# Transformer layers with line-memory gating, self and cross attention, FFN and experts

A Trainium2 kernel in raw Bass, and a series of changes to it. Each change is traced through the code, then its result is given.

The kernel runs a stack of transformer layers on one core: gated projections, grouped self and cross attention, a quantised feed-forward part, a wide attention and a mixture of experts, in a loop over the batch. Matmuls and transposes go through PSUM banks, most of them handed out by `Ring` objects, `act` and `dve` empty the banks, `pool` takes part of the elementwise work and `sp` issues the loads. Each engine has a semaphore that its instructions raise by one; `after` waits for a `Token`, `now` names the present count, `back(n)` names an earlier one, and `own` makes an engine wait for its own instruction. Within attention, the first pass for the next head group is cut into `side` pieces that `some_side` issues between the score matmuls of the present group. Phases that reuse the shared area are separated by `nc.all_engine_barrier()`.

## The inputs

The reference program's inputs, by name, type and shape:

~~~text
x: float32 [4, 1024, 256]
ctx_1024: float32 [4, 154, 256]
L0_attn_qkv_w: float32 [256, 768]
L0_attn_qkv_b: float32 [768]
L0_attn_w1_write: float32 [256, 64]
L0_attn_w2_write: float32 [256, 64]
L0_attn_w1_read: float32 [256, 64]
L0_attn_w2_read: float32 [256, 64]
L0_attn_kv_geo_w: float32 [256, 512]
L0_attn_out_w: float32 [256, 256]
L0_attn_out_b: float32 [256]
L0_attn_kv_gate: float32 []
L0_attn_mem_scale: float32 [16]
L0_attn_decay_logits: float32 [16]
L0_xattn_Wq: float32 [256, 256]
L0_xattn_bq: float32 [256]
L0_xattn_Wk: float32 [256, 256]
L0_xattn_bk: float32 [256]
L0_xattn_Wv: float32 [256, 256]
L0_xattn_bv: float32 [256]
L0_xattn_Wo: float32 [256, 256]
L0_xattn_bo: float32 [256]
L0_ffn_w1: float32 [1024, 256]
L0_ffn_conv_w: float32 [1024, 1, 3]
L0_ffn_conv_b: float32 [1024]
L0_ffn_w2: float32 [256, 1024]
L1_attn_w_in: float32 [768, 256]
L1_attn_b_in: float32 [768]
L1_attn_w_out: float32 [256, 256]
L1_attn_b_out: float32 [256]
L1_xattn_Wq: float32 [256, 256]
L1_xattn_bq: float32 [256]
L1_xattn_Wk: float32 [256, 256]
L1_xattn_bk: float32 [256]
L1_xattn_Wv: float32 [256, 256]
L1_xattn_bv: float32 [256]
L1_ffn_router_w: float32 [16, 256]
L1_ffn_router_bias: float32 [16]
L1_ffn_up_proj: float32 [16, 256, 128]
L1_ffn_gate_proj: float32 [16, 256, 128]
L1_ffn_down_proj: float32 [16, 128, 256]
L1_ffn_sh_gate: float32 [256, 256]
L1_ffn_sh_up: float32 [256, 256]
L1_ffn_sh_down: float32 [256, 256]
~~~

## The kernel

This version passes the check below. Parts that the changes do not touch are left out, as marked.

~~~python
import math
from contextlib import ExitStack, contextmanager
from itertools import zip_longest
import numpy as np
import concourse.bass as bass
import concourse.mybir as mybir
F32 = mybir.dt.float32
BF16 = mybir.dt.bfloat16
U32 = mybir.dt.uint32
ALU = mybir.AluOpType
ACT = mybir.ActivationFunctionType
AX = mybir.AxisListType
P = 128
B, T, D, S = 4, 1024, 256, 154
NT = T // P
KD = D // P
H, DH = 16, 16
HG = 4
NG = H // HG
GW = HG * DH
HP = P // HG
HALF = 512
PARTS = 6
NR = PARTS * DH
NM = 3
HID = 1024
NH = HID // P
NE, ED = 16, 128
PAIRS = 21
CR = 7 * H
CTX = (128, S - 128)
FULL = (128,) * NT
ROUND = 12582912.0
LN_EPS = 1e-5
NEG = -1e30
J_SIGN = (1.0, -1.0, 1.0, 1.0, -1.0, 1.0)
class Token:
    def __init__(self, sem, count, loops):
        self.sem, self.count, self.loops = sem, count, loops
class Counts:
    def __init__(self, nc, per_trip):
        self.nc, self.per_trip = nc, per_trip
        self.count, self.loops, self.made, self.waited = {}, (), 0, {}
    def add(self, sem, n):
        self.count[sem] = self.count.get(sem, 0) + n
        return Token(sem, self.count[sem], self.loops)
    @contextmanager
    def loop(self, trips):
# ... lines 49 to 59 left out
        for s in self.count:
            self.count[s] = before.get(s, 0) + trips * each.get(s.name, 0)
    def wait(self, engine, who, token):
        assert self.loops[:len(token.loops)] == token.loops, "a token of a loop that has ended"
        key = (who, token.sem.name)
        if key in self.waited and self.waited[key] >= (len(token.loops), token.count):
            return
        self.waited[key] = (len(token.loops), token.count)
        value = token.count
        for i, number in token.loops:
# ... lines 70 to 77 left out
        def restart():
            self.nc.all_engine_barrier()
            for e, sems in engines:
                for s in sems:
                    e.sem_clear(s)
            self.nc.all_engine_barrier()
            self.count, self.waited = {}, {}
            for e, sems in engines[:-1]:
                e.sem_inc(sems[0], 1)
                self.add(sems[0], 1)
# ... lines 88 to 91 left out
class Engine:
    def __init__(self, counts, engine, sem):
        self.counts, self.engine, self.sem = counts, engine, sem
        engine.sem_inc(sem, 1)
        counts.add(sem, 1)
    def after(self, *tokens):
        for t in tokens:
            if t is not None:
                self.counts.wait(self.engine, self.sem.name, t)
    def done(self, instruction):
        instruction.then_inc(self.sem, 1)
        return self.counts.add(self.sem, 1)
    def now(self):
        return self.counts.add(self.sem, 0)
    def back(self, n):
        t = self.now()
        return Token(t.sem, t.count - n, t.loops)
    def own(self, instruction):
        t = self.done(instruction)
        self.after(t)
        return t
class Ring:
    def __init__(self, n, width=1, first=0):
        self.n, self.width, self.first, self.at, self.free = n, width, first, 0, [None] * n
    def take(self, engine):
        slot = self.at % self.n
        self.at += 1
        if self.free[slot] is not None:
            engine.after(self.free[slot])
        self.free[slot] = None
        return slot
    def release(self, slot, token):
        self.free[slot] = token
    def place(self, slot):
        return self.first + slot * self.width
class Area:
    def __init__(self, whole, words):
        self.whole, self.words, self.at = whole, words, 0
    def reset(self):
        self.at = 0
    def take(self, *shape, dtype=F32):
# ... lines 133 to 143 left out
        return v.rearrange(f"p ({' '.join(names)}) -> p {' '.join(names)}", **sizes)
def spread(ap, axis, n):
    v = ap.unsqueeze(axis)
    shape = list(v.shape)
    shape[axis] = n
    return v.broadcast_to(shape)
def widen(ap, n):
    shape = list(ap.shape)
    shape[-1] = n
    return ap.broadcast_to(shape)
def build_program(nc, io, per_trip):
    c = Counts(nc, per_trip)
    ctx = ExitStack()
    with ctx:
        sem = lambda name: ctx.enter_context(nc.semaphore(name))
        sb = lambda name, *shape, dtype=F32: ctx.enter_context(nc.sbuf_tensor(name, [P, *shape], dtype))
# ... lines 160 to 169 left out
        owned = [(e.engine, (e.sem,)) for e in (pe, act, dve, pool, ready)] + \
            [(sp, (sem_x, sem_row, *sem_expert, sem_comb, sem_out))]
        def load(dst, src, s):
            sp.dma_start(dst, src).then_inc(s, 16)
            return c.add(s, 16)
        def sp_after(*tokens):
            for t in tokens:
                c.wait(sp, "sp", t)
        psum = ctx.enter_context(nc.psum_tensor("psum", [P, 8, HALF], F32))
# ... lines 179 to 201 left out
        def phase():
            nc.all_engine_barrier()
            area.reset()
# ... lines 205 to 236 left out
        def square_root(v, n, eps, at):
            s0, s1, s2 = (small[:, at + j * n:at + (j + 1) * n] for j in range(3))
            t = dve.own(nc.vector.tensor_scalar(s2, v, eps, None, ALU.add))
            act.after(t)
            t = act.done(nc.scalar.activation(s0, s2, ACT.Sqrt))
            dve.after(t)
            dve.own(nc.vector.tensor_scalar(s0, s0, 1e-18, None, ALU.max))
            dve.own(nc.vector.reciprocal(s1, s0))
            dve.own(nc.vector.tensor_tensor(s1, s1, s2, ALU.mult))
            dve.own(nc.vector.tensor_tensor(s0, s0, s1, ALU.add))
            dve.own(nc.vector.tensor_scalar(s0, s0, 0.5, None, ALU.mult))
            return s0
        def layer_norm():
# ... lines 250 to 260 left out
            return [dve.done(nc.vector.tensor_scalar(xn[:, i, :], x[:, i, :], mv[:, 2 * i:2 * i + 1],
                                                     rstd[:, i:i + 1], ALU.subtract, ALU.mult))
                    for i in range(NT)]
        def turn_xn(ready):
            for j in range(NT // 2):
                pe.after(ready[2 * j + 1])
# ... lines 267 to 276 left out
        def norm_phase():
            turn_xn(layer_norm())
            phase()
        def x_tile(i, k):
            return xT[:, k, 1 + P * i:1 + P * (i + 1)]
        def ctx_tile(i, k):
            return ctxT[:, k, P * i:P * i + CTX[i]]
        def project(out, tile, rows, w, ready=None):
            for k in range(KD):
                ins = nc.tensor.matmul(out, tile(k), w[:, k, :], start=(k == 0), stop=(k == KD - 1))
            return pe.done(ins)
        def add_bias(dst, src, bias, token, ring, slot):
            dve.after(token)
            t = dve.done(nc.vector.tensor_tensor(dst, src, bias, ALU.add))
            ring.release(slot, t)
            return t
        def attention(q_all, k_all, v_all, keys, causal, oT):
# ... lines 294 to 299 left out
            V = area.take(ns, HG, HP)
# ... lines 301 to 303 left out
            idle = xn[:, :, :].rearrange("p i d -> p (i d)").rearrange("p (four i d) -> p four i d", four=4, i=NT)
            tops = small[:, 0:2 * HG * NT].rearrange("p (h i two) -> p h i two", h=HG, two=2)
            top, top_rest = small[:, 64:96], small[:, 96:128]
            top_bf = small[:, 128:128 + 48].bitcast(BF16).rearrange("p (a b) -> p a b", b=NM)
            pool.own(nc.gpsimd.memset(kT[NR:rows, :, :], 1.0))
            pool.own(nc.gpsimd.memset(V, 1.0))
            dve.own(nc.vector.memset(small[:, 0:2 * HG * NT], -3e38))
            def split(e, g, by=None):
                eng, ops = (dve, nc.vector) if (by or (dve, pool)[e]) is dve else (pool, nc.gpsimd)
                src, n = ((q_all, NT), (k_all, ns))[e]
                flat, r = (idle[:, 2 * e + j, 0:n, :].rearrange("p i (h d) -> p (i h) d", d=DH) for j in range(2))
                part = parts[e][:, 0:n * HG]
                high, mid, last = ((0, 1, 2), (3, 4), 5) if e == 0 else ((0, 3, 5), (1, 4), 2)
                turned = pe.now()
                def step(op, *args):
                    def run():
                        eng.after(eng.now(), turned)
                        eng.done(op(*args))
                    return run
                at = lambda j: part[:, :, j, :]
                copy, minus = ops.tensor_copy, ops.tensor_tensor
                return [step(copy, idle[:, 2 * e, 0:n, :], src[:, :, bass.ds(g * GW, GW)]),
                        step(copy, at(high[0]), flat),
                        step(minus, r, flat, at(high[0]), ALU.subtract),
                        step(copy, at(mid[0]), r),
                        step(minus, at(last), r, at(mid[0]), ALU.subtract),
                        step(copy, at(high[1]), at(high[0])),
                        step(copy, at(high[2]), at(high[0])),
                        step(copy, at(mid[1]), at(mid[0]))]
            def first_pass(following, cut_keys=None):
                ring = Ring(3, first=4)
                turned, last = {}, {}
                cut, copied = (dve.now(), cut_keys or pool.now()), ready.now()
                def turn(e, h):
                    sizes = FULL if e == 0 else keys
                    pe.after(cut[e])
                    slot = ring.take(pe)
                    dst = bank(ring.place(slot)).bitcast(BF16)
                    for i, size in enumerate(sizes):
                        src = parts[e][0:size, i * HG + h].rearrange("p a b -> p (a b)")
                        ins = nc.tensor.transpose(dst[0:NR, i * P:i * P + size], src, ident_bf[0:size, 0:size])
                    act.after(pe.done(ins), copied)
                    turned[h] = act.done(nc.scalar.copy(ahead[e][0:NR, h, 0:sum(sizes)], dst[0:NR, 0:sum(sizes)]))
                    ring.release(slot, turned[h])
                def largest(h, tiles, part, s0, n):
                    slot = ring.take(pe)
                    pe.after(turned[h])
                    whole = bank(ring.place(slot))[:, 0:len(tiles) * n].rearrange("p (a n) -> p a n", n=n)
                    for a, i in enumerate(tiles):
                        dst = whole[:, a]
                        masked = causal and P * i < nk and s0 <= P * i < s0 + n
                        ins = nc.tensor.matmul(dst, ahead[0][0:NR, h, i * P:(i + 1) * P],
                                               ahead[1][0:NR, h, s0:s0 + n],
                                               start=True, stop=not masked, skip_group_check=True)
                        if masked:
                            ins = nc.tensor.matmul(dst[:, P * i - s0:n], ident_bf[:, :], tri_bf[:, 0:s0 + n - P * i],
                                                   start=False, stop=True, skip_group_check=True)
                    dve.after(pe.done(ins))
                    t = dve.done(nc.vector.tensor_reduce(tops[:, h, tiles[0]:tiles[-1] + 1, part], whole, AX.X, ALU.max))
                    ring.release(slot, t)
                    last[h] = t
# ... lines 365 to 377 left out
                def turn_top(h):
                    pe.after(last[h])
                    slot = ring.take(pe)
                    dst = bank(ring.place(slot)).bitcast(BF16)
                    for i in range(NT):
                        ins = nc.tensor.transpose(dst[NR:rows, i * P:(i + 1) * P], top_bf[:, h * NT + i, :], ident_bf[:, :])
                    act.after(pe.done(ins))
                    to = qT if h == HG - 1 else ahead[0]
                    ring.release(slot, act.done(nc.scalar.copy(to[NR:rows, h, :], dst[NR:rows, 0:T])))
                def split_keys():
                    for run in split(1, following):
                        run()
                pieces = [(turn, 0, 0), (turn, 1, 0)]
                for h in range(HG):
# ... lines 392 to 400 left out
                    if h:
                        extra += [(negate, h - 1, stage) for stage in range(5)] + [None, (turn_top, h - 1)]
                    if h == HG - 1 and following is not None:
                        queries = [(run,) for run in split(0, following)]
                        extra = [(split_keys,)] + [p for pair in zip_longest(extra, queries) for p in pair]
                    at = 0
                    for j, unit in enumerate(units):
                        pieces.append(unit)
                        upto = max(-(-len(extra) * (j + 1) // len(units)), min(len(extra), j + 1))
                        pieces += [p for p in extra[at:upto] if p]
                        at = upto
                return pieces, [(negate, HG - 1, stage) for stage in range(5)] + [(turn_top, HG - 1)]
            def finish(tail, scored):
                def bring(e, heads, r):
                    dve.after(scored, filled)
                    ready.done(nc.vector.tensor_copy((qT, kT)[e][0:r, heads, :], ahead[e][0:r, heads, :]))
                filled = act.now()
                act.after(scored)
                brings = [(1, slice(0, 2), NR), (1, slice(2, 4), NR), (0, slice(0, 2), rows), (0, slice(2, 3), rows),
                          (0, slice(3, 4), NR)]
                for (piece, *args), b in zip_longest(tail, brings):
                    piece(*args)
                    if b:
                        bring(*b)
            def group(g, more):
                valued, divided = pe.now(), dve.now()
                act.after(divided)
                pool.after(valued)
                v_ready = pool.own(nc.gpsimd.tensor_copy(
                    V[:, :, :, 0:DH], v_all[:, :, bass.ds(g * GW, GW)].rearrange("p i (h d) -> p i h d", d=DH)))
                act.after(valued)
                pe.after(ready.now(), act.now())
                side, tail = first_pass((g + 2) % NG) if more else ([], [])
                pending = []
                acc, acc_free = bank(7), [act.now()]
                scores, prob = Ring(2, 2), Ring(4)
                steps = [(half, s) for half in range(2) for s in range(ns) if not causal or P * s < HALF * (half + 1)]
                def score(half, s, between):
                    end = HALF * (half + 1)
                    t0 = max(HALF * half, P * s) if causal else HALF * half
                    n, size, out = end - t0, keys[s], []
                    for hp in range(2):
                        slot = scores.take(pe)
                        at = scores.place(slot)
                        for a in range(2):
                            h = 2 * hp + a
                            masked = causal and t0 == P * s
                            ins = nc.tensor.matmul(bank(at + a)[0:size, 0:n], kT[0:rows, h, P * s:P * s + size],
                                                   qT[0:rows, h, t0:end], start=True, stop=not masked,
                                                   skip_group_check=True)
                            if masked:
                                w = min(P, n)
                                ins = nc.tensor.matmul(bank(at + a)[0:size, 0:w], tri_bf[:, 0:size], ident_bf[:, 0:w],
                                                       start=False, stop=True, skip_group_check=True)
                        t = pe.done(ins)
                        ps = prob.take(act)
                        act.after(t)
                        t = act.done(nc.scalar.activation(probs[0:size, ps, :, 0:n], banks(at, 2)[0:size, :, 0:n],
                                                          ACT.Exp, scale=DH ** -0.5))
                        scores.release(slot, t)
                        out.append((ps, t))
                        between()
                    return t0 - HALF * half, n, size, out
                def values(half, s, t0, n, size, out):
                    last = steps[-1] == (half, s) or steps[steps.index((half, s)) + 1][0] != half
                    pe.after(*(t for _, t in out), v_ready)
                    if s == 0:
                        pe.after(acc_free[0])
                    for h in range(HG):
                        ps = out[h // 2][0]
                        ins = nc.tensor.matmul(acc[HP * h:HP * (h + 1), t0:t0 + n], V[0:size, s, h, :],
                                               probs[0:size, ps, h % 2, 0:n], start=(s == 0), stop=last,
                                               skip_group_check=True)
                    t = pe.done(ins)
                    for ps, _ in out:
                        prob.release(ps, t)
                    if last:
                        act.after(t)
                        acc_free[0] = t = act.done(nc.scalar.copy(kept[:, half], acc))
                        sums = low_turned.rearrange("p (n c) -> p n c", c=32)[:, :, DH]
                        inverse = small[:, 192:192 + HALF // 32]
                        dst = oT[:, bass.ds(g, 1), HALF * half:HALF * (half + 1)].rearrange("p a t -> p (a t)")
                        stages = [(nc.vector.transpose, low_turned, kept[:, half]), (nc.vector.reciprocal, inverse, sums),
                                  (nc.vector.transpose, low.rearrange("p (n c) -> p n c", c=32), spread(inverse, 2, 32)),
                                  (nc.vector.tensor_tensor, dst, kept[:, half], low, ALU.mult)]
                        def run(stage, t=t, stages=stages):
                            op, *args = stages[stage]
                            dve.after(t, dve.now())
                            dve.done(op(*args))
                        pending.extend((run, k) for k in range(4))
                places = 4 * len(steps) - 3
                run = [0, 0]
                def some_side():
                    run[0] += 1
                    upto = min(len(side), -(-len(side) * run[0] // places))
                    for piece, *args in side[run[1]:upto]:
                        piece(*args)
                    run[1] = upto
                    if pending:
                        piece, arg = pending.pop(0)
                        piece(arg)
                waiting = score(*steps[0], lambda: None)
                for j, step in enumerate(steps):
                    if j + 1 < len(steps):
                        following = score(*steps[j + 1], some_side)
                        scored = pe.now()
                    some_side()
                    if j == len(steps) - 1:
                        assert run[1] == len(side)
                        if more:
                            finish(tail[:-1], scored)
                        values(*step, *waiting)
                        if more:
                            act.after(scored)
                            piece, *args = tail[-1]
                            piece(*args)
                    else:
                        values(*step, *waiting)
                        some_side()
                    waiting = following
                for piece, arg in pending:
                    piece(arg)
            for e in (1, 0):
                for run in split(e, 0, by=dve):
                    run()
            side, tail = first_pass(1, dve.now())
            for piece, *args in side:
                piece(*args)
            finish(tail, pe.now())
            pe.after(pool.now())
            with c.loop(NG - 1) as g:
# ... lines 532 to 534 left out
        def out_project(oT, w, bias):
            ring = Ring(8)
            for i in range(NT):
                slot = ring.take(pe)
                for g in range(NG):
                    ins = nc.tensor.matmul(bank(slot)[:, 0:D], oT[:, g, P * i:P * (i + 1)], w[:, g, :],
                                           start=(g == 0), stop=(g == NG - 1))
                dve.after(pe.done(ins))
                dve.own(nc.vector.tensor_tensor(x[:, i, :], x[:, i, :], bank(slot)[:, 0:D], ALU.add))
                t = dve.done(nc.vector.tensor_tensor(x[:, i, :], x[:, i, :], bias[:, :], ALU.add))
                ring.release(slot, t)
            phase()
        def gated_projections(qkv):
            lines = xn[:, :, :]
            fresh = area.take(NT, 2 * D)
            proj, evacuated = Ring(4), {}
            def project_tile(i):
                for w0, w1, weights, dst in ((0, D, resident["qkv"], qkv), (D, 3 * D, resident["qkv"], qkv),
                                             (0, 2 * D, resident["kv_geo"], fresh)):
                    slot = proj.take(pe)
                    t = project(bank(slot)[:, 0:w1 - w0], lambda k: x_tile(i, k), P, weights[:, :, w0:w1])
                    act.after(t)
                    evacuated[i] = act.done(nc.scalar.copy(dst[:, i, w0:w1], bank(slot)[:, 0:w1 - w0]))
                    proj.release(slot, evacuated[i])
                pool.after(evacuated[i])
                pool.done(nc.gpsimd.tensor_tensor(qkv[:, i, :], qkv[:, i, :], resident["qkv_b"][:, :], ALU.add))
            for i in range(NT):
                at = bank(4 + i // 2)[:, 256 * (i % 2):256 * (i % 2 + 1)]
                for k in range(KD):
                    nc.tensor.matmul(at[:, 0:64], xT[:, k, P * i:P * (i + 1)], resident["geo"][:, k, 0:64],
                                     start=(k == 0), stop=(k == KD - 1))
                for k in range(KD):
                    ins = nc.tensor.matmul(at[:, 64:256], x_tile(i, k), resident["geo"][:, k, 64:256],
                                           start=(k == 0), stop=(k == KD - 1))
                if i % 2:
                    act.after(pe.done(ins))
                    copied = act.done(nc.scalar.copy(lines[:, i - 1:i + 1, :].rearrange("p a c -> p (a c)"), bank(4 + i // 2)))
            dve.after(copied)
            for i in range(0, 2):
                project_tile(i)
            pts = lines.rearrange("p i (w r) -> p (i w) r", w=2).rearrange("p n (two c h) -> p n two c h", two=2, c=4)
            one, two = pts[:, :, 0], pts[:, :, 1]
            LN_pair = area.take(2, 2 * NT, 6 * H)
            L, N = (LN_pair[:, a].rearrange("p n (k h) -> p n k h", k=6) for a in range(2))
            LN = area.take(2 * NT, 6, H)
            for i, (k0, n) in enumerate(((0, 3), (3, 2), (5, 1))):
                dve.done(nc.vector.tensor_tensor(L[:, :, k0:k0 + n, :], spread(one[:, :, i, :], 2, n),
                                                 two[:, :, i + 1:4, :], ALU.mult))
                t = dve.done(nc.vector.tensor_tensor(N[:, :, k0:k0 + n, :], one[:, :, i + 1:4, :],
                                                     spread(two[:, :, i, :], 2, n), ALU.mult))
            dve.after(t)
            flat = lambda v: v.rearrange("p a b c -> p (a b c)")
            dve.own(nc.vector.tensor_tensor(flat(L), flat(L), flat(N), ALU.subtract))
            dve.own(nc.vector.tensor_tensor(flat(N), flat(L), flat(L), ALU.mult))
            n2, s0, s1, rn = (area.take(2 * NT * H) for _ in range(4))
            dve.own(nc.vector.tensor_reduce(n2.rearrange("p (a h) -> p a h", h=H), N.rearrange("p a k h -> p a h k"),
                                            AX.X, ALU.add))
            act.after(dve.now())
            dve.after(act.done(nc.scalar.activation(s0, n2, ACT.Sqrt)))
            for i in range(2, NT - 2):
                project_tile(i)
            dve.own(nc.vector.tensor_scalar(s0, s0, 1e-18, None, ALU.max))
            dve.own(nc.vector.reciprocal(s1, s0))
            dve.own(nc.vector.tensor_tensor(s1, s1, n2, ALU.mult))
            dve.own(nc.vector.tensor_tensor(s0, s0, s1, ALU.add))
            dve.own(nc.vector.tensor_scalar(s0, s0, 0.5, 1e-12, ALU.mult, ALU.max))
            dve.own(nc.vector.reciprocal(rn, s0))
            by = lambda v, w: v.rearrange("p (i w) k h -> p i w k h", w=2)[:, :, w]
            rnv = rn.rearrange("p (i w h) -> p i w h", w=2, h=H)
            for k in range(6):
                dve.done(nc.vector.tensor_tensor(by(LN, 0)[:, :, k, :], by(L, 0)[:, :, 5 - k, :], rnv[:, :, 0, :], ALU.mult))
                t = dve.done(nc.vector.scalar_tensor_tensor(out=by(LN, 1)[:, :, k, :], in0=by(L, 1)[:, :, k, :],
                                                            scalar=J_SIGN[k], in1=rnv[:, :, 1, :],
# ... lines 608 to 611 left out
            for p in range(6):
                n = 6 - p
                t = dve.done(nc.vector.tensor_tensor(prods[:, :, s:s + n, :], spread(LN[:, :, p, :], 2, n),
                                                     LN[:, :, p:6, :], ALU.mult))
                s += n
# ... lines 617 to 621 left out
            for w in range(2):
                for q in range(3):
                    slot = ring.take(pe)
                    dst = banks(ring.place(slot), 2).rearrange("p a b -> p (a b)")
                    for i in range(NT):
                        ins = nc.tensor.transpose(dst[0:CR, P * i:P * (i + 1)],
                                                  flat_prods[:, 2 * i + w, q * CR:(q + 1) * CR], ident[:, :])
                    act.after(pe.done(ins))
                    got[w, q] = act.done(nc.scalar.copy(turned[0:CR, w, q, :], dst[0:CR, :]))
                    ring.release(slot, got[w, q])
            for i in range(NT - 2, NT):
                project_tile(i)
            state = LN_pair.rearrange("p a n k -> p (a n k)")[:, 0:3 * T].rearrange("p (q t) -> p q t", q=3)
            for q in range(3):
                dve.after(got[0, q])
                t = dve.done(nc.vector.tensor_tensor_scan(state[0:CR, q, :], widen(decay[0:CR, :], T),
                                                          turned[0:CR, 0, q, :], 0.0, ALU.mult, ALU.add))
            dve.after(t, got[1, 2])
            read = turned[0:CR, 1]
            dve.done(nc.vector.memset(read[:, :, 0:1], 0.0))
            t = dve.done(nc.vector.tensor_tensor(read[:, :, 1:T], read[:, :, 1:T], state[0:CR, :, 0:T - 1], ALU.mult))
            pe.after(t, act.now())
            for i in range(NT):
                for q in range(3):
                    ins = nc.tensor.matmul(bank(4)[:, H * i:H * (i + 1)], turned[0:CR, 1, q, P * i:P * (i + 1)],
                                           resident["pair_sum"][0:CR, q, :], start=(q == 0), stop=(q == 2))
            dve.after(pe.done(ins))
            t = dve.own(nc.vector.tensor_tensor(gate[:, :, :], bank(4)[:, 0:H * NT].rearrange("p (i h) -> p i h", h=H),
                                                spread(mem_decay[:, :], 1, NT), ALU.mult))
            act.after(t)
            dve.after(act.done(nc.scalar.activation(gate[:, :, :], gate[:, :, :], ACT.Sigmoid)))
            t = dve.own(nc.vector.tensor_scalar(gate[:, :, :], gate[:, :, :], resident["kv_gate"][:, 0:1], None, ALU.mult))
            biased = pool.now()
            for eng, ops, i0, i1 in ((pool, nc.gpsimd, 6, NT), (dve, nc.vector, 0, 3), (dve, nc.vector, 3, 6)):
                eng.after(t, act.now(), biased)
                for a in range(2):
                    part = fresh[:, i0:i1, D * a:D * (a + 1)].rearrange("p i (h d) -> p i h d", h=H)
                    eng.done(ops.tensor_tensor(part, part, spread(gate[:, i0:i1, :], 3, DH), ALU.mult))
                eng.after(eng.now())
                eng.done(ops.tensor_tensor(qkv[:, i0:i1, D:3 * D], qkv[:, i0:i1, D:3 * D], fresh[:, i0:i1, :], ALU.add))
            nc.all_engine_barrier()
        def column_to_rows(columns, dst):
            diag = area.take(NT, P)
            for i in range(NT):
                t = dve.done(nc.vector.tensor_scalar(diag[:, i, :], ident[:, :], columns[:, i:i + 1], None, ALU.mult))
            pe.after(t)
            for i in range(NT):
                ins = nc.tensor.matmul(banks(6, 2).rearrange("p a b -> p (a b)")[:, P * i:P * (i + 1)], ones[:, :],
                                       diag[:, i, :], start=True, stop=True)
            t = pe.done(ins)
            act.after(t)
            return act.done(nc.scalar.copy(dst, banks(6, 2).rearrange("p a b -> p (a b)")))
        def quantiser(top, inverse, scale, w_inverse):
            dve.own(nc.vector.tensor_scalar(top, top, 1e-5, None, ALU.max))
            dve.own(nc.vector.reciprocal(scale, top))
            dve.own(nc.vector.tensor_scalar(scale, scale, 127.0, None, ALU.mult))
            dve.own(nc.vector.tensor_scalar(inverse, top, 1.0 / 127.0, w_inverse, ALU.mult, ALU.mult))
# ... lines 679 to 723 left out
            def convolve(m):
                dve.after(middle[m])
                dve.own(nc.vector.scalar_tensor_tensor(out=conv[:, m, :], in0=hid[:, m, 0:T], scalar=w[:, m, 0:1],
                                                       in1=conv[:, m, :], op0=ALU.mult, op1=ALU.add))
                t = dve.done(nc.vector.scalar_tensor_tensor(out=conv[:, m, :], in0=hid[:, m, 2:2 + T], scalar=w[:, m, 2:3],
                                                            in1=conv[:, m, :], op0=ALU.mult, op1=ALU.add))
                act.after(t)
                act.own(nc.scalar.activation(conv[:, m, :], conv[:, m, :], ACT.Silu))
                filled[m] = act.done(nc.scalar.activation(hid[:, m, 0:T], conv[:, m, :], ACT.Abs))
            def raise_top(m):
                dve.after(filled[m], dve.now())
                return dve.done(nc.vector.tensor_tensor(hi, hi, hid[:, m, 0:T], ALU.max))
# ... lines 736 to 772 left out
        def wide_attention():
# ... lines 774 to 800 left out
            E = area.take(2, S)
            ET = area.take(2, 2, P)
# ... lines 803 to 832 left out
        def experts(b):
# ... lines 834 to 842 left out
            hid_free = [None, None]
            waiting = []
            def load_weights(parity, e):
                wg, wu, wd, _ = sets[parity]
                s = sem_expert[parity]
                load(wg, io["w_gate"][bass.ds(e, 1)].rearrange("a k p e -> p (a k) e"), s)
                load(wu, io["w_up"][bass.ds(e, 1)].rearrange("a k p e -> p (a k) e"), s)
                load(wd, io["w_down"][bass.ds(e, 1)].rearrange("a p d -> p (a d)"), s)
            def load_row(parity, e):
                return load(sets[parity][3], io["combine"][bass.ds(e, 1), :].broadcast_to([P, T]), sem_expert[parity])
            def down():
                if not waiting:
                    return
                half, wd, ready, first, last = waiting.pop()
                pe.after(ready)
                for i in range(4):
                    tile = 4 * half + i
                    ins = nc.tensor.matmul(out[:, tile, :], hid[:, half, P * i:P * (i + 1)], wd,
                                           start=(first and tile % 2 == 0), stop=last, skip_group_check=True)
                hid_free[half] = pe.done(ins)
            def unit(half, weights, weight, ready, first=False, last=False):
                wg, wu, wd = weights
                slot = pair.take(pe)
# ... lines 866 to 880 left out
                if weight is not None:
                    dve.after(ready)
                    t = dve.done(nc.vector.tensor_tensor(hid[:, half, :], hid[:, half, :],
                                                         weight[:, HALF * half:HALF * (half + 1)], ALU.mult))
                waiting.append((half, wd, t, first, last))
            act_free = [None, None]
            shared = [(resident["sh_gate"][:, :, ED * j:ED * (j + 1)], resident["sh_up"][:, :, ED * j:ED * (j + 1)],
# ... lines 888 to 930 left out
            load_row(1, 1)
            def expert(parity, ready, replace=None):
                for half in range(2):
                    unit(half, sets[parity][0:3], sets[parity][3], ready)
                    if half == 0 and replace is not None:
                        sp_after(pe.now())
                        load_weights(1 - parity, replace)
                        ready_next = load_row(1 - parity, replace)
                return ready_next if replace is not None else None
            def units_before():
                hid_free[:] = [pe.now()] * 2
                act_free[:] = pair.free = [dve.back(2)] * 2
                half, wd, _, first, last = waiting.pop()
                waiting.append((half, wd, dve.now(), first, last))
            expert(0, ready)
            with c.loop(NE // 2 - 1) as j:
# ... lines 947 to 962 left out
        with c.fresh_loop(B, owned) as b:
# ... lines 964 to 980 left out
            area.at = mark
            oT = area.take(NG, T)
            attention(qkv[:, :, 0:D], qkv[:, :, D:2 * D], qkv[:, :, 2 * D:3 * D], FULL, True, oT)
            out_project(oT, resident["out0"], resident["out0_b"])
            norm_phase()
            oT = area.take(NG, T)
            q = area.take(NT, D)
            kv = area.take(2, 2 * D)
            mark = area.at
            ring = Ring(8)
            kraw, qraw, t1, t2 = area.take(2, D), area.take(NT, D), area.take(NT * H, 8), area.take(NT * H, 8)
            for i in range(NT):
                slot = ring.take(pe)
                t = project(bank(slot)[:, 0:D], lambda k: x_tile(i, k), P, resident["cross_q"])
                add_bias(qraw[:, i, :], bank(slot)[:, 0:D], resident["cross_qb"][:, :], t, ring, slot)
            for i, n in enumerate(CTX):
                slot = ring.take(pe)
                t = project(bank(slot)[0:n, :], lambda k: ctx_tile(i, k), n, resident["cross_kv"])
                add_bias(kraw[0:n, i, :], bank(slot)[0:n, 0:D], resident["cross_kvb"][0:n, 0:D], t, ring, slot)
                dve.after(add_bias(kv[0:n, i, D:2 * D], bank(slot)[0:n, D:2 * D], resident["cross_kvb"][0:n, D:2 * D], t, ring, slot))
            def rotate(dst, src, i, n):
                even = lambda v, o: v.rearrange("p (h f two) -> p two h f", f=8, two=2)[:, o]
                xe, xo = even(src[0:n, i, :], 0), even(src[0:n, i, :], 1)
                cos = spread(resident["cos"][0:n, i, :], 1, H)
                sin = spread(resident["sin"][0:n, i, :], 1, H)
                a1, a2 = t1[0:n, 0:H, :], t2[0:n, 0:H, :]
                for o, (u, v, op) in enumerate(((cos, sin, ALU.subtract), (sin, cos, ALU.add))):
                    dve.done(nc.vector.tensor_tensor(a1, xe, u, ALU.mult))
                    dve.own(nc.vector.tensor_tensor(a2, xo, v, ALU.mult))
                    dve.own(nc.vector.tensor_tensor(even(dst, o), a1, a2, op))
            for i in range(NT):
                rotate(q[:, i, :], qraw, i, P)
            for i, n in enumerate(CTX):
                rotate(kv[0:n, i, 0:D], kraw, i, n)
            nc.all_engine_barrier()
            area.at = mark
            attention(q, kv[:, :, 0:D], kv[:, :, D:2 * D], CTX, True, oT)
            out_project(oT, resident["cross_o"], resident["cross_ob"])
            bit_ffn()
            norm_phase()
            qkv = area.take(NT, 3 * D)
            oT = area.take(NG, T)
            mark = area.at
            ring = Ring(8)
            for i in range(NT):
                for a, w in ((0, D), (D, 2 * D)):
                    slot = ring.take(pe)
                    t = project(bank(slot)[:, 0:w], lambda k: x_tile(i, k), P, resident["qkv1"][:, :, a:a + w])
                    add_bias(qkv[:, i, a:a + w], bank(slot)[:, 0:w], resident["qkv1_b"][:, a:a + w], t, ring, slot)
            nc.all_engine_barrier()
# ... lines 1031 to 1037 left out
def tiles(w):
    return np.ascontiguousarray(w.reshape(w.shape[0] // P, P, -1).transpose(1, 0, 2))
def rows(v, n=P):
    return np.ascontiguousarray(np.tile(v.reshape(1, -1), (n, 1)))
def head_rows(w):
    n = w.shape[1]
    out = np.zeros((HG, HP, NG, n), np.float32)
    out[:, :DH] = w.reshape(NG, HG, DH, n).transpose(1, 2, 0, 3)
    return out.reshape(P, NG, n)
# ... lines 1047 to 1060 left out
def kernel(**i):
# ... lines 1062 to 1068 left out
    resident = {
# ... lines 1070 to 1074 left out
        "logit_rows": np.ascontiguousarray(np.tile(logit, P // H).reshape(P, 1)),
# ... lines 1076 to 1095 left out
    def write(per_trip):
        nc = bacc.Bacc("TRN2", target_bir_lowering=False, num_devices=1)
        io = {k: nc.dram_tensor("in_" + k, v.shape, F32, kind="ExternalInput").ap() for k, v in arrays.items()}
        io["combine"] = nc.dram_tensor("combine", (NE, T), F32, kind="Internal").ap()
        io["out"] = nc.dram_tensor("out", (B, T, D), F32, kind="ExternalOutput").ap()
        build_program(nc, io, per_trip)
        return nc
# ... lines 1103 to 1107 left out
~~~

## The check

Each version is built for the chip and then run in the instruction-level simulator with its race detector on. The run must end, and the outputs must be finite and agree with the reference within bounds. A version can fail by a data race (a PSUM bank conflict among them), a semaphore race, a deadlock, NaN or inf, wrong values, a read of memory that it has not written, or a refusal by the build. The simulator fills memory that was never written with NaN and refuses most reads of bytes that still belong to an earlier tile.

## Change 1, to the kernel above

~~~diff
--- before.py
+++ after.py
@@ -591,8 +591,6 @@
                                             AX.X, ALU.add))
             act.after(dve.now())
             dve.after(act.done(nc.scalar.activation(s0, n2, ACT.Sqrt)))
-            for i in range(2, NT - 2):
-                project_tile(i)
             dve.own(nc.vector.tensor_scalar(s0, s0, 1e-18, None, ALU.max))
             dve.own(nc.vector.reciprocal(s1, s0))
             dve.own(nc.vector.tensor_tensor(s1, s1, n2, ALU.mult))
@@ -651,9 +649,8 @@
             act.after(t)
             dve.after(act.done(nc.scalar.activation(gate[:, :, :], gate[:, :, :], ACT.Sigmoid)))
             t = dve.own(nc.vector.tensor_scalar(gate[:, :, :], gate[:, :, :], resident["kv_gate"][:, 0:1], None, ALU.mult))
-            biased = pool.now()
             for eng, ops, i0, i1 in ((pool, nc.gpsimd, 6, NT), (dve, nc.vector, 0, 3), (dve, nc.vector, 3, 6)):
-                eng.after(t, act.now(), biased)
+                eng.after(t, act.now(), pool.now())
                 for a in range(2):
                     part = fresh[:, i0:i1, D * a:D * (a + 1)].rearrange("p i (h d) -> p i h d", h=H)
                     eng.done(ops.tensor_tensor(part, part, spread(gate[:, i0:i1, :], 3, DH), ALU.mult))
~~~

The change removes the loop that calls `project_tile(i)` for `i` in `range(2, NT - 2)` and replaces the saved `biased` token with `pool.now()` evaluated in each gating iteration. Two things are to be checked: whether every tile of `fresh` and `qkv` read by the gating loop is written first by `project_tile`, and whether each `pool.now()` names a count that `pool` can reach without waiting on later `dve` work.

`project_tile` fills `qkv[:, i, :]` and `fresh[:, i, :]` for one tile with three `act` copies, and `pool` then adds `resident["qkv_b"]` to that tile. With `NT` = 8 the calls that stay are `range(0, 2)` and `range(NT - 2, NT)`, so tiles 0, 1, 6 and 7 are written. The gating loop reads `(6, NT)` on `pool`, then `(0, 3)` and `(3, 6)` on `dve`.

The `pool` part finds its two tiles. The first `dve` multiply takes `fresh[:, 0:3, 0:D]`: tiles 0 and 1 hold projections, and tile 2 holds nothing that `project_tile` stored. That multiply reads memory that has not been written. The add on `qkv[:, 0:3, D:3 * D]` also finds nothing in tile 2 that `project_tile` stored, but it is issued after the two multiplies; `(3, 6)` comes later still.

In the `dve` iterations `pool.now()` also counts the three gating instructions of `pool`. Those wait on `t` and `act.now()`, both issued earlier, and on no later `dve` work, so every count is reachable. The waits hold; the missing tiles decide.

Verdict: it reads memory that it has not written, or goes out of bounds.

Result: the version read memory that it had not written, or went out of bounds.

~~~text
RuntimeError: Attempt to read data for sbuf tensor work (id: 59) accessed memory that's partially uninitialized
~~~

## Change 2, to the kernel above

~~~diff
--- before.py
+++ after.py
@@ -570,7 +570,7 @@
                     act.after(pe.done(ins))
                     copied = act.done(nc.scalar.copy(lines[:, i - 1:i + 1, :].rearrange("p a c -> p (a c)"), bank(4 + i // 2)))
             dve.after(copied)
-            for i in range(0, 2):
+            for i in range(NT - 2):
                 project_tile(i)
             pts = lines.rearrange("p i (w r) -> p (i w) r", w=2).rearrange("p n (two c h) -> p n two c h", two=2, c=4)
             one, two = pts[:, :, 0], pts[:, :, 1]
@@ -591,8 +591,6 @@
                                             AX.X, ALU.add))
             act.after(dve.now())
             dve.after(act.done(nc.scalar.activation(s0, n2, ACT.Sqrt)))
-            for i in range(2, NT - 2):
-                project_tile(i)
             dve.own(nc.vector.tensor_scalar(s0, s0, 1e-18, None, ALU.max))
             dve.own(nc.vector.reciprocal(s1, s0))
             dve.own(nc.vector.tensor_tensor(s1, s1, n2, ALU.mult))
@@ -651,9 +649,8 @@
             act.after(t)
             dve.after(act.done(nc.scalar.activation(gate[:, :, :], gate[:, :, :], ACT.Sigmoid)))
             t = dve.own(nc.vector.tensor_scalar(gate[:, :, :], gate[:, :, :], resident["kv_gate"][:, 0:1], None, ALU.mult))
-            biased = pool.now()
             for eng, ops, i0, i1 in ((pool, nc.gpsimd, 6, NT), (dve, nc.vector, 0, 3), (dve, nc.vector, 3, 6)):
-                eng.after(t, act.now(), biased)
+                eng.after(t, act.now(), pool.now())
                 for a in range(2):
                     part = fresh[:, i0:i1, D * a:D * (a + 1)].rearrange("p i (h d) -> p i h d", h=H)
                     eng.done(ops.tensor_tensor(part, part, spread(gate[:, i0:i1, :], 3, DH), ALU.mult))
~~~

The change issues `project_tile` for tiles 0 to `NT - 3` ahead of the pairwise products and evaluates `pool.now()` in each gating iteration instead of saving `biased`. Two things are to be checked: whether each reuse of a `proj` bank waits for the `act` copy out of it, and whether each `pool.now()` covers the bias adds to `qkv` and is reachable without later `dve` work.

`proj = Ring(4)` hands out banks 0 to 3, and each `project_tile` takes three. The first loop makes 18 takes and the last loop 6 on the same ring. From the fifth take on, `take` makes `pe` wait for the token stored by `proj.release(slot, evacuated[i])`, which is the `act` copy out of that bank. The line projections use `bank(4 + i // 2)`, banks 4 to 7. No `pe` instruction stands between the old and the new place of tiles 2 to 5, so the `pe` order is unchanged. `Sqrt` now follows 18 copies, which wait on `pe` alone; `pe` waits on earlier copies, so no wait closes a circle with `dve`.

Each bias add follows `pool.after(evacuated[i])`, the third copy of its tile on a strict FIFO engine. All eight adds are issued before the gating loop, so every `pool.now()` counts them. For `dve` it also counts three gating instructions on tiles 6 and 7, which wait only on `t`, `act.now()` and `pool` itself. `act.now()` counts all 24 copies, so both `fresh` and `qkv` are complete.

Verdict: it passes the check.

Result: the version passed the check.

## Change 3, to the kernel above

~~~diff
--- before.py
+++ after.py
@@ -499,7 +499,7 @@
                     if pending:
                         piece, arg = pending.pop(0)
                         piece(arg)
-                waiting = score(*steps[0], lambda: None)
+                waiting = score(*steps[0], some_side)
                 for j, step in enumerate(steps):
                     if j + 1 < len(steps):
                         following = score(*steps[j + 1], some_side)
~~~

The change passes `some_side` instead of an empty function to the first `score` call, so side pieces may be issued between its head pairs. Two things are to be checked: whether each piece of `side` is issued exactly once, with `run[1] == len(side)` at the assertion, as `run[0]` counts against `places`, and whether pieces issued during that call touch only banks and buffers already released to them.

With L = `len(steps)`, the first `score` now calls `some_side` twice, each of the first L - 1 steps calls it four times, and the last step once before the assertion: 4L - 1 calls against `places = 4 * len(steps) - 3`. `upto` reaches `len(side)` by call 4L - 3, and `min` keeps it there, so the last two slices `side[run[1]:upto]` are empty. Since `run[1] = upto` after each call, every piece is issued once and the assertion holds. Where `side` is `[]`, both sides are 0.

The first `score` uses `scores = Ring(2, 2)`, banks 0 to 3; the pieces use `Ring(3, first=4)`, banks 4 to 6; `acc` is bank 7. The first piece, `(turn, 0, 0)`, waits for `cut[0]`, which is `dve.now()` and covers all earlier reductions out of banks 4 to 6. `pe.after(ready.now(), act.now())` covers the `act` copies out of them. Writes into `ahead` wait for `copied`, the last `bring`. `pending` is empty during that call. Later pieces may now precede `pending` stages on `dve`, but each stage waits for `dve.now()` and writes only `low_turned`, `inverse`, `low` and `oT`, which no printed piece names.

Verdict: it passes the check.

Result: the version passed the check.
